# A change to a kernel

A Trainium2 kernel in Tile. Each change is traced through the code before it is run; then its result is given, and at the end why.

## The reference

~~~python
import numpy as np
import jax
import jax.numpy as jnp
def _softmax(x, axis=-1):
    return jax.nn.softmax(x, axis=axis)
def _gelu(x):
    return jax.nn.gelu(x, approximate=True)
def _silu(x):
    return jax.nn.silu(x)
def _sigmoid(x):
    return jax.nn.sigmoid(x)
def _layernorm(x, axis=-1, eps=1e-05):
    m = jnp.mean(x, axis=axis, keepdims=True)
    v = jnp.var(x, axis=axis, keepdims=True)
    return (x - m) / jnp.sqrt(v + eps)
def _scatter_add(tgt, idx, src, axis=0):
    return tgt.at[idx].add(src)
def _segment_sum(src, seg, n):
    return jax.ops.segment_sum(src, seg, n)
kernel_name = 'mk_gnn_ffn_d1_gnn_r8_8e7c6c'
def setup_inputs(seed: int=0):
    np.random.seed(seed)
    _w = jnp.asarray
    def _rec_inputs():
        import jax
        import jax.numpy as jnp
        _gk = jax.random.key(seed)
        x = -0.0002117 + 1 * jax.random.normal(jax.random.fold_in(_gk, 1), (6250, 256), jnp.float32)
        src = jax.random.randint(jax.random.fold_in(_gk, 2), (100000,), 0, 6250, jnp.int32)
        dst = jnp.minimum((6250 * jax.random.uniform(jax.random.fold_in(_gk, 3), (100000,)) ** 2.0).astype(jnp.int32), 49999)
        _o = jnp.argsort(dst, stable=True)
        src = src[_o]
        dst = dst[_o]
        edge_attr_2 = jax.random.uniform(jax.random.fold_in(_gk, 11), (100000, 2), jnp.float32, 0.0, 1)
        return (x, src, dst, edge_attr_2)
    x, src, dst, edge_attr_2 = _rec_inputs()
    def _L0_gnn_setup():
        import jax, jax.numpy as jnp
        import numpy as np
        N_NODES = 12500
        N_EDGES = 200000
        IN_FEATS = 256
        OUT_FEATS = 64
        NUM_HEADS = 4
        key = jax.random.key(seed)
        k_h, k_adj, k_dir, k_wf, k_wr, k_af = jax.random.split(key, 6)
        h = jax.random.normal(k_h, (N_NODES, IN_FEATS), dtype=jnp.float32)
        adj = jax.random.randint(k_adj, (2, N_EDGES), 0, N_NODES, dtype=jnp.int64)
        bit = jax.random.randint(k_dir, (N_EDGES,), 0, 2).astype(jnp.float32)
        direction = jnp.stack([bit, 1.0 - bit], axis=1)
        s_w = float(np.sqrt(6.0 / (IN_FEATS + OUT_FEATS)))
        s_a = float(np.sqrt(6.0 / (NUM_HEADS + OUT_FEATS)))
        W_forward = jax.random.uniform(k_wf, (OUT_FEATS, IN_FEATS), jnp.float32, -s_w, s_w)
        W_reverse = jax.random.uniform(k_wr, (OUT_FEATS, IN_FEATS), jnp.float32, -s_w, s_w)
        attn_forward = jax.random.uniform(k_af, (1, NUM_HEADS, OUT_FEATS), jnp.float32, -s_a, s_a)
        return {'h': h, 'adj': adj, 'direction': direction, 'W_forward': W_forward, 'W_reverse': W_reverse, 'attn_forward': attn_forward}
    _L0_gnn_all = _L0_gnn_setup()
    _L0_gnn_in = {k: v for k, v in _L0_gnn_all.items() if k in ('W_forward', 'W_reverse', 'attn_forward')}
    del _L0_gnn_all
    def _L0_ffn_setup():
        import math
        import jax, jax.numpy as jnp
        import numpy as np
        CAPACITY_FACTOR = 1.25
        key = jax.random.key(seed)
        ks = jax.random.split(key, 5)
        B, L, D, F, E = (8, 1024, 256, 1024, 8)
        h = jax.random.normal(ks[0], (B, L, D), dtype=jnp.float32)
        gate_w = jax.random.normal(ks[1], (D, E), dtype=jnp.float32) * 0.02
        gate_b = jnp.zeros((E,), dtype=jnp.float32)
        w1 = jax.random.normal(ks[2], (E, D, F), dtype=jnp.float32) * (1.0 / math.sqrt(D))
        b1 = jnp.zeros((E, F), dtype=jnp.float32)
        w2 = jax.random.normal(ks[3], (E, F, D), dtype=jnp.float32) * (1.0 / math.sqrt(F))
        b2 = jnp.zeros((E, D), dtype=jnp.float32)
        return {'h': h, 'gate_w': gate_w, 'gate_b': gate_b, 'w1': w1, 'b1': b1, 'w2': w2, 'b2': b2}
    _L0_ffn_all = _L0_ffn_setup()
    _L0_ffn_in = {k: v for k, v in _L0_ffn_all.items() if k in ('gate_w', 'gate_b', 'w1', 'b1', 'w2', 'b2')}
    del _L0_ffn_all
    return {'x': x, 'src': src, 'dst': dst, 'edge_attr_2': edge_attr_2, 'L0_gnn_W_forward': _L0_gnn_in['W_forward'], 'L0_gnn_W_reverse': _L0_gnn_in['W_reverse'], 'L0_gnn_attn_forward': _L0_gnn_in['attn_forward'], 'L0_ffn_gate_w': _L0_ffn_in['gate_w'], 'L0_ffn_gate_b': _L0_ffn_in['gate_b'], 'L0_ffn_w1': _L0_ffn_in['w1'], 'L0_ffn_b1': _L0_ffn_in['b1'], 'L0_ffn_w2': _L0_ffn_in['w2'], 'L0_ffn_b2': _L0_ffn_in['b2']}
def reference(x, src, dst, edge_attr_2, L0_gnn_W_forward, L0_gnn_W_reverse, L0_gnn_attn_forward, L0_ffn_gate_w, L0_ffn_gate_b, L0_ffn_w1, L0_ffn_b1, L0_ffn_w2, L0_ffn_b2):
    import jax
    import jax.numpy as jnp
    def _L0_gnn_ref(h, adj, direction, W_forward, W_reverse, attn_forward):
        import jax, jax.numpy as jnp
        import numpy as np
        N_NODES = 12500
        N_EDGES = 200000
        IN_FEATS = 256
        OUT_FEATS = 64
        NUM_HEADS = 4
        N = h.shape[0]
        H = attn_forward.shape[1]
        h_fwd = h @ W_forward.T
        h_rev = h @ W_reverse.T
        src, dst = (adj[0], adj[1])
        messages = h_fwd[src] * direction[:, 0:1] + h_rev[src] * direction[:, 1:2]
        scores = jnp.einsum('ef,hf->eh', messages, attn_forward[0])
        scores = jax.nn.leaky_relu(scores, negative_slope=0.2)
        exp_scores = jnp.exp(scores - scores.max(axis=0, keepdims=True))
        sum_exp = jax.ops.segment_sum(exp_scores, dst, num_segments=N)
        norm = exp_scores / (sum_exp[dst] + 1e-10)
        outs = [jax.ops.segment_sum(messages * norm[:, hd:hd + 1], dst, num_segments=N) for hd in range(H)]
        out = jnp.stack(outs, axis=1)
        return out.reshape(N, -1)
    def _L0_ffn_ref(h, gate_w, gate_b, w1, b1, w2, b2):
        import math
        import jax, jax.numpy as jnp
        import numpy as np
        CAPACITY_FACTOR = 1.25
        B, L, D = h.shape
        E = gate_w.shape[1]
        T = B * L
        C = max(1, math.ceil(CAPACITY_FACTOR * T / E))
        x = h.reshape(T, D)
        logits = x @ gate_w + gate_b
        probs = jax.nn.softmax(logits, axis=-1)
        idx = jnp.argmax(probs, axis=-1)
        prb = jnp.take_along_axis(probs, idx[:, None], axis=1)[:, 0]
        one_hot = jax.nn.one_hot(idx, E, dtype=jnp.float32)
        pos = (jnp.cumsum(one_hot, axis=0) * one_hot).sum(-1).astype(jnp.int32) - 1
        kept = pos < C
        pos_safe = jnp.where(kept, pos, C)
        buf = jnp.zeros((E, C, D), dtype=h.dtype).at[idx, pos_safe].set(x, mode='drop')
        hmid = jax.nn.relu(jnp.einsum('ecd,edf->ecf', buf, w1) + b1[:, None, :])
        ybuf = jnp.einsum('ecf,efd->ecd', hmid, w2) + b2[:, None, :]
        pos_g = jnp.minimum(pos, C - 1)
        y_tok = ybuf[idx, pos_g] * (prb * kept)[:, None]
        y = y_tok.reshape(B, L, D)
        y = jnp.nan_to_num(y, nan=0.0, posinf=10000.0, neginf=-10000.0)
        return y
    edge_index = jnp.stack([src, dst])
    x = x + _L0_gnn_ref(_layernorm(x, axis=-1), edge_index, edge_attr_2, L0_gnn_W_forward, L0_gnn_W_reverse, L0_gnn_attn_forward)
    x = x + _L0_ffn_ref(_layernorm(x, axis=-1)[None], L0_ffn_gate_w, L0_ffn_gate_b, L0_ffn_w1, L0_ffn_b1, L0_ffn_w2, L0_ffn_b2)[0]
    return x
~~~

## The kernel

This version passes the check below. Parts that the changes do not touch are left out, as marked.

~~~python
from contextlib import ExitStack
import concourse.bass as bass
import concourse.tile as tile
from concourse import mybir
from concourse._compat import with_exitstack
from concourse.masks import make_identity
F32 = mybir.dt.float32
I32 = mybir.dt.int32
AF = mybir.ActivationFunctionType
OP = mybir.AluOpType
AX = mybir.AxisListType
P = 128
# ... lines 13 to 31 left out
):
    nc = tc.nc
    N, D = x.shape
    NE = src.shape[0]
    _, H, O = attn.shape
    E, _, FF = w1.shape
    DC, FC = D // P, FF // P
    EPS = 1e-5
    CAP = max(1, -((-5 * N) // (4 * E)))
    CH = 7
    NT = -(-N // P)
    NCK = NT // CH
# ... lines 44 to 53 left out
    ACC = H * O + H
# ... lines 55 to 57 left out
    NSLOT = E * CAP
    const = ctx.enter_context(tc.tile_pool(name="const", bufs=1))
    wpool = ctx.enter_context(tc.tile_pool(name="wexp", bufs=2))
    dram = ctx.enter_context(tc.tile_pool(name="dram", bufs=1, space=bass.MemoryType.DRAM))
    ident = const.tile([P, P], F32, name="ident")
    make_identity(nc, ident)
    before = const.tile([P, P], F32, name="before")
# ... lines 65 to 75 left out
    zeros = const.tile([P, 1024], F32, name="zeros")
# ... lines 77 to 79 left out
    nc.gpsimd.affine_select(out=big, in_=big, compare_op=OP.is_gt, fill=-1e30, base=P - 1,
                            pattern=[[0, 1]], channel_multiplier=-1)
    node_tab = dram.tile([N, ROW], F32, name="node_tab")
    tabs = [dram.tile([TROWS, ACC], F32, name=f"tab{k}") for k in range(NTAB)]
    buf = dram.tile([NSLOT + NT * P, D], F32, name="buf")
    ybuf = dram.tile([NSLOT + 1, D], F32, name="ybuf")
# ... lines 86 to 92 left out
    def load_nodes(t, c):
        r0 = c * CH * P
# ... lines 95 to 98 left out
        r1 = (NT - 1) * P
        nc.sync.dma_start(t[:, :CH - 1, :], x[r0:r1, :].rearrange("(n p) d -> p n d", p=P))
        nc.sync.dma_start(t[:LAST, CH - 1, :], x[r1:N, :])
    def store_nodes(to, t, c):
        r0 = c * CH * P
# ... lines 104 to 106 left out
        r1 = (NT - 1) * P
# ... lines 108 to 129 left out
    with tc.tile_pool(name="p1", bufs=2) as p1, \
            tc.tile_pool(name="ps1", bufs=2, space=bass.MemoryType.PSUM) as ps1:
# ... lines 132 to 166 left out
    ep = edges.enter_context(tc.tile_pool(name="edges", bufs=1))
# ... lines 168 to 187 left out
    nc.gpsimd.iota(tri, pattern=[[0, 1]], base=TRASH, channel_multiplier=1)
# ... lines 189 to 196 left out
    with tc.tile_pool(name="p2", bufs=4) as p2:
        for g, (j0, j1) in enumerate(groups):
            n = j1 - j0
            gt = p2.tile([P, G, ROW], F32, name="gt")
            for j in range(j0, j1):
                nc.gpsimd.indirect_dma_start(
                    out=gt[:, j - j0, :], out_offset=None, in_=node_tab,
                    in_offset=bass.IndirectOffsetOnAxis(ap=srci[:, j:j + 1], axis=0))
# ... lines 205 to 218 left out
    with tc.tile_pool(name="p3", bufs=2) as p3, \
            tc.tile_pool(name="ps3", bufs=2, space=bass.MemoryType.PSUM) as ps3:
# ... lines 221 to 227 left out
        for g, (j0, j1) in enumerate(groups):
# ... lines 229 to 264 left out
            for i in range(n):
# ... lines 266 to 269 left out
                nc.gpsimd.indirect_dma_start(
                    out=tabs[(j0 + i) % NTAB],
                    out_offset=bass.IndirectOffsetOnAxis(ap=idx[:, i:i + 1], axis=0),
                    in_=r, in_offset=None, compute_op=OP.add)
    edges.close()
    late = ctx.enter_context(tc.tile_pool(name="late", bufs=1))
    x2 = [late.tile([P, CH, D], F32, name=f"x2_{c}") for c in range(NCK)]
# ... lines 277 to 284 left out
    nc.sync.dma_start(gb, bass.AP(tensor=gate_b.tensor, offset=gate_b.offset, ap=[[0, P], [1, E]]))
# ... lines 286 to 289 left out
    base = late.tile([P, E], F32, name="base")
    nc.vector.tensor_scalar(base, rank, -float(CAP), float(CAP * E), op0=OP.mult, op1=OP.add)
    ij = late.tile([P, NT], I32, name="ij")
    nc.gpsimd.iota(ij, pattern=[[P, NT]], base=NSLOT, channel_multiplier=1)
    own = late.tile([P, NT], F32, name="own")
# ... lines 295 to 298 left out
    with tc.tile_pool(name="p4", bufs=2) as p4, \
            tc.tile_pool(name="ps4", bufs=2, space=bass.MemoryType.PSUM) as ps4:
        for c in range(NCK):
            n0, n1 = c * CH, (c + 1) * CH
            r0 = n0 * P
# ... lines 304 to 318 left out
            h = p4.tile([P, CH, D], F32, name="h2", bufs=3)
# ... lines 320 to 342 left out
            prob = p4.tile([P, CH], F32, name="prob")
# ... lines 344 to 360 left out
            has = p4.tile([P, CH], F32, name="has")
# ... lines 362 to 370 left out
            for n in range(CH):
                put = nc.gpsimd.indirect_dma_start(
                    out=buf,
                    out_offset=bass.IndirectOffsetOnAxis(ap=to_put[:, n0 + n:n0 + n + 1], axis=0),
# ... lines 375 to 378 left out
    with tc.tile_pool(name="p5", bufs=2) as p5, \
            tc.tile_pool(name="ps5", bufs=2, space=bass.MemoryType.PSUM) as ps5:
# ... lines 381 to 387 left out
        nc.sync.dma_start(b2b, bass.AP(tensor=b2.tensor, offset=b2.offset, ap=[[0, P], [D, E], [1, D]]))
        half = -(-CAP // 2)
        spans = [(0, half), (half, CAP)]
        rows = [(r, min(r + P, CAP)) for r in range(0, CAP, P)]
        for e in range(E):
# ... lines 393 to 397 left out
            for q in range(0, len(rows), 2):
                pt = ps5.tile([P, DC, 2 * P], F32, name="pt5")
                for i, (a, b) in enumerate(rows[q:q + 2]):
                    xe = p5.tile([P, D], F32, name="xe", bufs=8)
# ... lines 402 to 420 left out
                py = ps5.tile([P, D], F32, name="py")
# ... lines 422 to 431 left out
    with tc.tile_pool(name="p6", bufs=2) as p6:
        for c in range(NCK):
            t = p6.tile([P, CH, D], F32, name="yt")
            for n in range(CH):
                j = c * CH + n
                yg = p6.tile([P, D], F32, name="yg", bufs=4)
                nc.gpsimd.indirect_dma_start(
                    out=yg, out_offset=None, in_=ybuf,
                    in_offset=bass.IndirectOffsetOnAxis(ap=to_get[:, j:j + 1], axis=0))
                nc.scalar.activation(t[:, n, :], yg, AF.Copy, scale=weight[:, j:j + 1])
            fin = p6.tile([P, CH, D], I32, name="fin")
# ... lines 443 to 466 left out
):
    nc = tc.nc
    N, D = x.shape
    NE = src.shape[0]
    _, H, O = attn.shape
    E, _, FF = w1.shape
    DC, FC = D // P, FF // P
    EPS = 1e-5
    CAP = max(1, -((-5 * N) // (4 * E)))
    CH = 7
    NT = -(-N // P)
    NCK = NT // CH
# ... lines 479 to 482 left out
    ACC = H * O + H
    ET = -(-NE // P)
    EFULL = NE // P
    EREST = NE - EFULL * P
    EB = -(-ET // P)
    GB = 12
    def tiles_of(n, sign):
        u = (n / N) ** 0.5
# ... lines 491 to 500 left out
    TROWS = N + P - 1
    PASS = (256, 256, 256, 256)
    NP = len(PASS)
    SM = max(PASS)
    OFF = [sum(PASS[:p]) for p in range(NP + 1)]
    TOT = OFF[NP]
    NSLOT = E * TOT
    CK = 4
    chunks = [list(range(t, min(t + CK, NT))) for t in range(1, NT, CK)] + [[0]]
# ... lines 510 to 512 left out
    flags = ctx.enter_context(tc.tile_pool(name="flags", bufs=1))
    bad_i = flags.tile([1, 1], I32, name="bad_i")
    dram = ctx.enter_context(tc.tile_pool(name="dram", bufs=1, space=bass.MemoryType.DRAM))
    node_tab = dram.tile([N, ROW], F32, name="node_tab")
# ... lines 517 to 523 stand in the diff
    wpool = fast.enter_context(tc.tile_pool(name="wexp", bufs=2))
    ident = const.tile([P, P], F32, name="ident")
    make_identity(nc, ident)
    upto = const.tile([P, P], F32, name="upto")
    nc.gpsimd.memset(upto, 1.0)
    nc.gpsimd.affine_select(out=upto, in_=upto, compare_op=OP.is_ge, fill=0.0, base=0,
                            pattern=[[1, P]], channel_multiplier=-1)
    first_row = const.tile([P, P], F32, name="first_row")
    nc.gpsimd.memset(first_row, 1.0)
    nc.gpsimd.affine_select(out=first_row, in_=first_row, compare_op=OP.is_ge, fill=0.0, base=0,
                            pattern=[[0, P]], channel_multiplier=-1)
# ... lines 535 to 538 left out
    zeros = const.tile([P, 1024], F32, name="zeros")
    nc.vector.memset(zeros, 0.0)
    no_edge = const.tile([P, 1], F32, name="no_edge")
    nc.gpsimd.memset(no_edge, 0.0)
    nc.gpsimd.affine_select(out=no_edge, in_=no_edge, compare_op=OP.is_ge, fill=-1e30,
                            base=EREST - 1, pattern=[[0, 1]], channel_multiplier=-1)
    iq = const.tile([P, P], I32, name="iq")
    nc.gpsimd.iota(iq, pattern=[[1, P]], base=0, channel_multiplier=0)
    lane = const.tile([P, P], F32, name="lane")
    nc.vector.tensor_copy(lane, iq)
    def load_nodes(t, tiles):
        n, r0 = len(tiles), tiles[0] * P
        if tiles[-1] < NT - 1:
            nc.sync.dma_start(t, x[r0:r0 + n * P, :].rearrange("(n p) d -> p n d", p=P))
            return
        nc.vector.memset(t[96:P, n - 1, :], 0.0)
        r1 = (NT - 1) * P
        nc.sync.dma_start(t[:, :n - 1, :], x[r0:r1, :].rearrange("(n p) d -> p n d", p=P))
        nc.sync.dma_start(t[:LAST, n - 1, :], x[r1:N, :])
    def store_nodes(to, t, tiles):
        n, r0 = len(tiles), tiles[0] * P
# ... lines 560 to 562 left out
        r1 = (NT - 1) * P
# ... lines 564 to 588 left out
    with tc.tile_pool(name="p1", bufs=2) as p1, \
            tc.tile_pool(name="ps1", bufs=2, space=bass.MemoryType.PSUM) as ps1:
# ... lines 591 to 607 left out
        for c in range(NCK):
            xt = p1.tile([P, CH, D], F32, name="xt", bufs=3)
            tiles = list(range(c * CH, (c + 1) * CH))
# ... lines 611 to 623 left out
    ep = edges.enter_context(tc.tile_pool(name="edges", bufs=1))
# ... lines 625 to 635 left out
    with tc.tile_pool(name="pi", bufs=1) as pi, \
            tc.tile_pool(name="psi", bufs=2, space=bass.MemoryType.PSUM) as psi:
# ... lines 638 to 668 left out
    with tc.tile_pool(name="psf", bufs=1, space=bass.MemoryType.PSUM) as psf:
# ... lines 670 to 686 left out
    for tile_, g0, g1 in lasts:
        nc.vector.tensor_tensor(carry_from[:, g0:g1], tile_, high[:, g0:g1], OP.is_equal)
    base_f = pp.tile([1, NG], F32, name="base_f")
    nc.vector.tensor_scalar(base_f, begin[0:1, :], 0.0, float(N - 1), op0=OP.max, op1=OP.min)
    nc.vector.tensor_copy(base_i, base_f)
    t0 = pp.tile([P, ET], F32, name="t0")
    nc.vector.tensor_scalar(t0[:, 0:HEAD], local[:, 0:HEAD], float(P - 1), None, op0=OP.subtract)
# ... lines 694 to 699 left out
    nc.vector.tensor_scalar(wrong[:, 2:3], wrong[:, 2:3], float(WROWS), None, op0=OP.is_gt)
# ... lines 701 to 705 left out
    nc.vector.tensor_scalar(wrong[0:1, 4:5], wrong[0:1, 4:5], 0.0, None, op0=OP.is_le)
    nc.vector.tensor_scalar(wrong[:, 5:6], starts[:, 0:1], float(P - 1), None, op0=OP.is_gt)
    ready = []
    nr = 0
    for tiles in chunks[:-1]:
        top = min((tiles[-1] + 1) * P, N)
        g = next((g for g, (i0, i1) in enumerate(groups) if i0 >= tiles_of(top, 1)), NG)
        if g < NG:
            nc.vector.tensor_scalar(t0[:, nr:nr + 1], starts[:, g:g + 1], float(top), None, op0=OP.is_lt)
            nr += 1
# ... lines 716 to 723 stand in the diff
    order = [(i, min(i + GB, TOP)) for i in range(HEAD, TOP, GB)]
    if TOP < ET:
        order.append((TOP, ET))
# ... lines 727 to 735 left out
    nc.scalar.dma_start(gb, bass.AP(tensor=gate_b.tensor, offset=gate_b.offset, ap=[[0, P], [1, E]]))
    b2b = ep.tile([P, E, D], F32, name="b2b")
    nc.scalar.dma_start(b2b, bass.AP(tensor=b2.tensor, offset=b2.offset, ap=[[0, P], [D, E], [1, D]]))
    b1t = ep.tile([P, E * FC], F32, name="b1t")
    with tc.tile_pool(name="pb1", bufs=1) as pb1, \
            tc.tile_pool(name="psb", bufs=1, space=bass.MemoryType.PSUM) as psb:
        b1n = pb1.tile([E * FC, P], F32, name="b1n")
# ... lines 743 to 746 left out
        ii = pb1.tile([P, NT], I32, name="ii")
        nc.gpsimd.iota(ii[:, :E], pattern=[[-1, E]], base=E, channel_multiplier=0)
        rank = ep.tile([P, E], F32, name="rank")
# ... lines 750 to 755 stand in the diff
        nc.vector.tensor_scalar(valid, own, float(NSLOT + N), None, op0=OP.is_lt)
    base = ep.tile([P, E], F32, name="base")
    nc.vector.tensor_scalar(base, rank, -float(TOT), float(TOT * E), op0=OP.mult, op1=OP.add)
    carry = ep.tile([P, E], F32, name="carry")
    nc.vector.memset(carry, 0.0)
# ... lines 761 to 766 stand in the diff
    place = ep.tile([P, NT], F32, name="place")
    prob = ep.tile([P, NT], F32, name="prob")
    slot = ep.tile([P, NT], F32, name="slot")
    weight = ep.tile([P, NT], F32, name="weight")
    to_get = ep.tile([P, NT], I32, name="to_get")
    to_put = ep.tile([P, NT], I32, name="to_put")
    tinies = ep.tile([P, len(chunks), H], F32, name="tinies")
# ... lines 774 to 783 stand in the diff
        def turn(b, k0, k1):
            o = P + H + b % 2 * (2 + H) * GB
            return fixed[:, o + k0 * GB:o + k1 * GB]
# ... lines 787 to 791 left out
        def term(to, nb, got):
            top = p4.tile([P, H], F32, name="top_s")
# ... lines 794 to 796 left out
            over = p4.tile([P, H], F32, name="over_s", bufs=2)
            nc.vector.tensor_reduce(over, pm, AX.X, OP.max)
            nc.vector.tensor_sub(over, over, shift)
            nc.vector.tensor_scalar(to, over, SPREAD, None, op0=OP.min)
            nc.scalar.activation(to, to, AF.Exp)
            yield 0.0
            nc.vector.tensor_scalar(to, to, 1e-10, None, op0=OP.mult)
            got.append(over)
        gts, vs = {}, {}
        pool_work = []
        def gathers(b):
            i0, i1 = order[b]
            gts[b] = p2.tile([P, GB, ROW], F32, name="gt", bufs=3)
            for i in range(i0, i1):
                nc.gpsimd.indirect_dma_start(
                    out=gts[b][:, i - i0, :], out_offset=None, in_=node_tab,
                    in_offset=bass.IndirectOffsetOnAxis(ap=srci[:, i:i + 1], axis=0))
                if (i - i0) % 2 == 1 and pool_work:
                    pool_work.pop(0)()
# ... lines 816 to 860 left out
        taken = {"released": 0, "passes": 0, "before": None, "pv": None}
        def windows(b, half):
# ... lines 863 to 874 left out
            if a0 == g0:
                taken["pv"] = ps2.tile([P, ACC], F32, name="pv", bufs=2)
            pv = taken["pv"]
            for i in range(a0, a1):
                if g and i == g1 - 1:
                    nc.tensor.matmul(pv[0:1, :], carry_from[:, g - 1:g], taken["before"], start=False, stop=False)
# ... lines 881 to 883 left out
            r = p2.tile([P, ACC], F32, name="r", bufs=3)
            nc.scalar.copy(r, pv)
            if g is None:
                nc.sync.dma_start(sums_b, r)
                return
            row = nc.values_load(base_i[0:1, g:g + 1], engines=(mybir.EngineType.SP,), min_val=0,
                                 max_val=N - 1, skip_runtime_bounds_check_because="clamped")
            nr = P if g == NG - 1 else WROWS
            nc.sync.dma_start(sums[bass.ds(row, nr), :], r[:nr, :])
            taken["before"] = vl if a1 == i1 else v[:, a1 - 1 - i0, :]
        def wide(a, k):
            return a.unsqueeze(2).to_broadcast([P, k, E])
        def every(a, k):
            return a.unsqueeze(1).to_broadcast([P, k, E])
        def route(c, p):
# ... lines 899 to 905 stand in the diff
            if n0 == 0:
                part_b = p4.tile([P, 1, ACC], F32, name="part_b")
                nc.sync.dma_start(part_b, sums_b[0:P, :].rearrange("(n p) a -> p n a", p=P))
# ... lines 909 to 913 left out
            den = p4.tile([P, CK, H], F32, name="den")[:, :k, :]
            nc.vector.tensor_scalar(den, part[:, :, H * O:ACC], 0.0, 3e38, op0=OP.is_equal, op1=OP.mult)
# ... lines 916 to 919 left out
            attn_out = part[:, :, 0:H * O].rearrange("p n (h o) -> p n h o", h=H)
            nc.vector.tensor_mul(attn_out, attn_out, den.unsqueeze(3).to_broadcast([P, k, H, O]))
            nc.vector.tensor_add(x2, x2, part[:, :, 0:H * O])
# ... lines 923 to 929 stand in the diff
                kk = min(2, k - n)
                pt = ps2.tile([P, 2, DC, P], F32, name="pt", tag="acc", bufs=3)
                for q in range(kk):
                    for d in range(DC):
                        nc.tensor.transpose(pt[:, q, d, :], h[:, n + q, d * P:(d + 1) * P], ident)
                ht = p4.tile([P, 2, DC, P], F32, name="ht", bufs=2)
                nc.scalar.copy(ht[:, :kk], pt[:, :kk])
                hts.append(ht)
            yield 0.43 * k
            pl = ps2.tile([P, CK, E], F32, name="pl", tag="acc", bufs=3)
# ... lines 940 to 944 left out
            lg = p4.tile([P, CK, E], F32, name="lg")[:, :k, :]
            nc.vector.tensor_add(lg, pl[:, :k, :], every(gb, k))
            top = p4.tile([P, CK], F32, name="top")[:, :k]
            nc.vector.tensor_reduce(top, lg, AX.X, OP.max)
            hot = hots[:, n0:n1, :]
            nc.vector.tensor_tensor(hot, lg, wide(top, k), OP.is_equal)
            nc.vector.tensor_mul(hot, hot, every(rank, k))
            first = p4.tile([P, CK], F32, name="first")[:, :k]
            nc.vector.tensor_reduce(first, hot, AX.X, OP.max)
            nc.vector.tensor_tensor(hot, hot, wide(first, k), OP.is_equal)
            if n1 == NT:
                nc.vector.tensor_mul(hot, hot, wide(valid[:, n0:n1], k))
            nc.vector.tensor_sub(lg, lg, wide(top, k))
            ex = p4.tile([P, CK, E], F32, name="ex")[:, :k, :]
            nc.scalar.activation(ex, lg, AF.Exp)
            pre = ps2.tile([P, 2, CK, E], F32, name="pre", tag="acc", bufs=3)
# ... lines 961 to 963 left out
            cum = p4.tile([P, CK, E], F32, name="cum")[:, :k, :]
            if n0 == 0:
                nc.vector.tensor_scalar(carry, carry, float(CAP), None, op0=OP.min)
                nc.vector.tensor_copy(head_n, pre[:, 1, 0, :])
# ... lines 968 to 970 left out
            nc.vector.tensor_add(cum, cum, pre[:, 0, :k])
            nc.vector.tensor_mul(cum, cum, hot)
# ... lines 973 to 978 stand in the diff
            has = p4.tile([P, CK], F32, name="has")[:, :k]
            if n0 == 0:
                nc.vector.tensor_copy(has, valid[:, n0:n1])
            else:
                nc.vector.scalar_tensor_tensor(has, place[:, n0:n1], float(CAP), valid[:, n0:n1],
                                               op0=OP.is_le, op1=OP.mult)
            tmp = p4.tile([P, CK], F32, name="tmp")[:, :k]
            nc.vector.tensor_sub(tmp, slot[:, n0:n1], own[:, n0:n1])
            nc.vector.tensor_mul(tmp, tmp, has)
            nc.vector.tensor_add(tmp, tmp, own[:, n0:n1])
            nc.vector.tensor_scalar(to_put[:, n0:n1], tmp, 0.0, float(NSLOT + NT * P - 1),
                                    op0=OP.max, op1=OP.min)
            def put(n):
# ... lines 992 to 998 stand in the diff
                    tc.declare_no_dep(ins.ins, other.ins, reason="rows of an earlier pass")
                puts.append(ins)
            todo.extend(lambda n=n: put(n) for n in range(k))
        def begin_pass(p):
            nc.vector.tensor_sub(lead, base, done)
            nc.vector.tensor_scalar(lead, lead, float(OFF[p] - 1), None, op0=OP.add)
        def end_pass(p):
            nc.vector.tensor_scalar(kept, carry, float(CAP), None, op0=OP.min)
            if p == NP - 1:
                nc.vector.tensor_copy(kept, carry)
            nc.vector.tensor_sub(late_by[:, p, :], kept, done)
            nc.vector.tensor_scalar(late_by[:, p, :], late_by[:, p, :], float(OFF[p]), float(OFF[min(p + 2, NP)]),
# ... lines 1011 to 1018 stand in the diff
                nc.sync.dma_start(w1s[i], w1[jobs[i][1]].rearrange("(c p) f -> p c f", p=P))
        def fetch_w2(i):
            if i < len(jobs):
                w2s[i] = wpool.tile([P, FC, D], F32, name="w2t")
                nc.sync.dma_start(w2s[i], w2[jobs[i][1]].rearrange("(c p) d -> p c d", p=P))
        def fetch_rows(i):
            if i < len(jobs) and i not in xs and jobs[i][0] < taken["released"]:
                p, e = jobs[i]
                S = PASS[p]
# ... lines 1028 to 1034 stand in the diff
            xT = p5.tile([P, DC, SM], F32, name="xT", bufs=1)
            for j0 in range(0, S // P, 2):
                k = min(2, S // P - j0)
                px = ps2.tile([P, DC, 2 * P], F32, name="px")[:, :, :k * P]
                for j in range(k):
                    for d in range(DC):
                        nc.tensor.transpose(px[:, d, j * P:(j + 1) * P], xe[:, j0 + j, d * P:(d + 1) * P], ident)
                nc.scalar.copy(xT[:, :, j0 * P:(j0 + k) * P], px)
                yield xT
        behind = []
        def outputs(py, i, j0, k):
            p, e = jobs[i]
            S = PASS[p]
            J = S // P
            a = e * TOT + OFF[p]
            y = p5.tile([P, 2, D], F32, name="y")[:, :k, :]
            nc.vector.tensor_add(y, py, b2b[:, e, :].unsqueeze(1).to_broadcast([P, k, D]))
# ... lines 1052 to 1060 stand in the diff
            cost = next(ffn, None)
            for job in late:
                outputs(*job)
            return cost
        def experts():
# ... lines 1066 to 1069 left out
            for i, (p, e) in enumerate(jobs):
                S = PASS[p]
                J = S // P
                FB = 512 // S
                while taken["released"] <= p:
# ... lines 1075 to 1079 left out
                w1t, w2t = w1s.pop(i), w2s.pop(i)
                hf = p5.tile([P, FC, SM], F32, name="hf", bufs=1)
                for f0 in range(0, FC, FB):
                    ph = ps2.tile([P, FB, S], F32, name="ph", tag="acc", bufs=3)
                    for f in range(f0, f0 + FB):
                        for d in range(DC):
                            nc.tensor.matmul(ph[:, f - f0, :], w1t[:, d, f * P:(f + 1) * P], xT[:, d, :S],
                                             start=(d == 0), stop=(d == DC - 1))
                    for f in range(f0, f0 + FB):
                        nc.scalar.activation(hf[:, f, :S], ph[:, f - f0, :], AF.Relu,
                                             bias=b1t[:, e * FC + f:e * FC + f + 1])
                    yield 0.85 * FB * J
# ... lines 1092 to 1095 left out
                for j0 in range(0, J, 2):
# ... lines 1097 to 1100 left out
                    py = ps2.tile([P, 2, D], F32, name="py", tag="acc", bufs=3)[:, :k, :]
# ... lines 1102 to 1107 left out
                    behind.append((py, i, j0, k))
                    yield 3.4
                fetch_w2(i + 2)
        def settle(n0, n1):
            k = n1 - n0
            has = p4.tile([P, NT], F32, name="has_l")[:, :k]
            if n0 > EARLY:
                t = p4.tile([P, NT, E], F32, name="cnt_l")[:, :k, :]
                nc.vector.tensor_mul(t, hots[:, n0:n1, :], every(head_n, k))
                nc.vector.tensor_reduce(has, t, AX.X, OP.add)
                nc.vector.tensor_add(has, has, place[:, n0:n1])
                nc.vector.scalar_tensor_tensor(has, has, float(CAP), valid[:, n0:n1], op0=OP.is_le, op1=OP.mult)
            else:
                nc.vector.tensor_copy(has, valid[:, n0:n1])
            nc.vector.tensor_mul(weight[:, n0:n1], prob[:, n0:n1], has)
            nc.vector.scalar_tensor_tensor(has, slot[:, n0:n1], -float(NSLOT), has, op0=OP.add, op1=OP.mult)
            nc.vector.tensor_scalar(has, has, 0.0, -float(NSLOT), op0=OP.min, op1=OP.max)
            nc.vector.tensor_scalar(to_get[:, n0:n1], has, float(NSLOT), None, op0=OP.add)
        fetched = []
        def fetch_outputs(tiles):
            k, n0 = len(tiles), tiles[0]
            yg = p6.tile([P, 2, D], F32, name="yg", bufs=3)[:, :k, :]
            for n in range(k):
                nc.gpsimd.indirect_dma_start(
                    out=yg[:, n, :], out_offset=None, in_=ybuf,
                    in_offset=bass.IndirectOffsetOnAxis(ap=to_get[:, n0 + n:n0 + n + 1], axis=0))
            xr = p6.tile([P, 2, D], F32, name="xr")[:, :k, :]
            nc.sync.dma_start(xr, x2_d[n0 * P:(n0 + k) * P, :].rearrange("(n p) d -> p n d", p=P))
            fetched.append((tiles, yg, xr))
        def finish():
            tiles, yg, xr = fetched.pop(0)
# ... lines 1139 to 1149 stand in the diff
        routing, todo = [], []
        ffn = experts()
        held = []
# ... lines 1153 to 1156 left out
        def routes_of(c):
# ... lines 1158 to 1160 left out
            if chunks[c][-1] == LASTS[next_p]:
                end_pass(next_p)
                wait_pass.append(next_p)
                next_p += 1
                if next_p < NP:
                    begin_pass(next_p)
                yield 0.0
        def step_routing(k):
            nonlocal credit
            for _ in range(k):
                while routing:
                    cost = next(routing[0], None)
                    if cost is None:
                        routing.pop(0)
# ... lines 1175 to 1177 left out
        def step_experts(share):
            nonlocal credit
            credit = min(credit + share, share)
            while credit > 0 and b > 12:
                cost = step_ffn()
                if cost is None:
# ... lines 1184 to 1187 left out
        started = {}
        for b in range(NB + 1):
            for p in [p for p, at in started.items() if b >= at]:
# ... lines 1191 to 1198 stand in the diff
            if b:
                windows(b - 1, 0)
            step_experts(SHARE / 2)
# ... lines 1202 to 1207 left out
            while next_c < len(chunks) and done_at[next_c] < b:
                routing.append(routes_of(next_c))
# ... lines 1210 to 1214 left out
            if b + 3 < NB:
                gathers(b + 3)
            if not pool_work and not held and not todo:
# ... lines 1218 to 1223 stand in the diff
                step_ffn()
        for put in pool_work + held + todo:
            put()
        taken["released"] = NP
        last = [0] + [t for t in LASTS[:-1]] + [NT - 1]
        fetch = []
        for q in range(NP):
            tiles = list(range(last[q] + 1, last[q + 1] + 1))
            fetch.append([tiles[i:i + 2] for i in range(0, len(tiles), 2)])
        fetch[-1].append([0])
# ... lines 1234 to 1258 stand in the diff
            pass
        over = got[0]
        near = p4.tile([P, len(chunks), H], F32, name="near")
        nc.vector.tensor_sub(near, tiny.unsqueeze(1).to_broadcast([P, len(chunks), H]), tinies)
        nc.vector.scalar_tensor_tensor(near, least, 2.0 ** -20, near, op0=OP.mult, op1=OP.subtract)
        bad = p4.tile([P, 5], F32, name="bad")
        nc.vector.tensor_reduce(bad[:, 0:1], near.rearrange("p c h -> p (c h)"), AX.X, OP.min)
        nc.vector.tensor_scalar(bad[:, 0:1], bad[:, 0:1], 0.0, 0.0, op0=OP.is_ge, op1=OP.is_equal)
        nc.vector.tensor_reduce(bad[:, 1:2], over, AX.X, OP.max)
        nc.vector.tensor_scalar(bad[:, 1:2], bad[:, 1:2], SPREAD, 0.0, op0=OP.is_le, op1=OP.is_equal)
        nc.vector.tensor_reduce(bad[:, 2:3], wrong, AX.X, OP.max)
        nc.vector.tensor_reduce(bad[:, 3:4], late_by[:, 0:NP, :].rearrange("p k e -> p (k e)"), AX.X, OP.max)
        nc.vector.tensor_reduce(bad[:, 4:5], bad[:, 0:4], AX.X, OP.max)
# ... lines 1272 to 1277 stand in the diff
                           skip_runtime_bounds_check_because="a count over 128 partitions")
    with tc.If(bad_v > 0):
        general_path(tc, x, src, dst, edge_attr, w_fwd, w_rev, attn, gate_w, gate_b, w1, b1, w2, b2, out)
# ... lines 1281 to 1283 left out
def kernel(**inputs):
# ... lines 1285 to 1291 left out
    for name in _INS:
        a = _np.ascontiguousarray(inputs[name])
        arrays[f"in_{name}_dram"] = a
        args.append(nc.dram_tensor(f"in_{name}_dram", a.shape, _mybir.dt.from_np(a.dtype), kind="ExternalInput").ap())
    for i, (shape, dtype) in enumerate(_OUTS):
        dt = _mybir.dt.from_np(_np.dtype(dtype))
        args.append(nc.dram_tensor(f"out_{i}_dram", shape, dt, kind="ExternalOutput").ap())
# ... lines 1299 to 1303 left out
~~~

## The check

Each version is built for the chip and then run in the instruction-level simulator with its race detector on. The run must end, and the outputs must be finite and agree with the reference within bounds. A version can fail by a data race, a semaphore race, a deadlock, NaN or inf, wrong values, a read of memory that it has not written, or a refusal by the build. The simulator fills memory that was never written with NaN and refuses most reads of bytes that still belong to an earlier tile. Tile gives a tile its slot at its first write; tiles of one tag take their slots in the order in which the code first writes them, while other ready work may be reordered; a deadlock over slots is found when the kernel is built.

## Change 1, to the kernel above

~~~diff
--- before.py
+++ after.py
@@ -517,7 +517,8 @@
     sums = dram.tile([TROWS, ACC], F32, name="sums")
     sums_b = dram.tile([P, ACC], F32, name="sums_b")
     x2_d = dram.tile([NT * P, D], F32, name="x2_d")
-    buf = dram.tile([NSLOT + NT * P, D], F32, name="buf")
+    BW = 2 * D + 2
+    buf = dram.tile([NSLOT + NT * P, BW], F32, name="buf")
     ybuf = dram.tile([NSLOT + 1, D], F32, name="ybuf")
     fast = ctx.enter_context(ExitStack())
     const = fast.enter_context(tc.tile_pool(name="const", bufs=1))
@@ -716,8 +717,17 @@
         ready.append(g)
     nc.vector.tensor_reduce(wrong[:, 6:7], t0[:, 0:nr], AX.X, OP.max)
     prep.close()
-    def clear(t, r):
-        nc.sync.dma_start(t[r:r + 512, :].rearrange("(p n) d -> p (n d)", n=4), zeros)
+    def clear(r):
+        nc.sync.dma_start(buf[r:r + 512, 0:D].rearrange("(p n) d -> p n d", n=4),
+                          zeros.rearrange("p (n d) -> p n d", n=4))
+    def clear_last(e):
+        r0, r1 = e * TOT + OFF[NP - 2], (e + 1) * TOT
+        J = (r1 - r0) // P
+        nc.sync.dma_start(ybuf[r0:r1, :].rearrange("(p n) d -> p (n d)", n=J), zeros[:, 0:J * D])
+        r0 = e * TOT + OFF[NP - 1]
+        J = (r1 - r0) // P
+        nc.sync.dma_start(buf[r0:r1, D:BW].rearrange("(p n) k -> p n k", n=J),
+                          zeros[:, 0:J * (D + 2)].rearrange("p (n k) -> p n k", k=D + 2))
     nc.sync.dma_start(sums[N:TROWS, :], zeros[0:TROWS - N, 0:ACC])
     nc.sync.dma_start(sums[0:P, :], zeros[:, 0:ACC])
     nc.sync.dma_start(ybuf[NSLOT:NSLOT + 1, :], zeros[0:1, :D])
@@ -750,6 +760,10 @@
         nc.vector.tensor_copy(rank, ii[:, :E])
         ij = pb1.tile([P, NT], I32, name="ij")
         nc.gpsimd.iota(ij, pattern=[[P, NT]], base=NSLOT, channel_multiplier=1)
+        il = pb1.tile([P, PASS[NP - 1] // P], I32, name="il")
+        nc.gpsimd.iota(il, pattern=[[1, PASS[NP - 1] // P]], base=1, channel_multiplier=PASS[NP - 1] // P)
+        nth = ep.tile([P, PASS[NP - 1] // P], F32, name="nth")
+        nc.vector.tensor_copy(nth, il)
         own = ep.tile([P, NT], F32, name="own")
         nc.vector.tensor_copy(own, ij)
         valid = ep.tile([P, NT], F32, name="valid")
@@ -761,6 +775,7 @@
     kept = ep.tile([P, E], F32, name="kept")
     done = ep.tile([P, E], F32, name="done")
     nc.vector.memset(done, 0.0)
+    room = ep.tile([P, E], F32, name="room")
     lead = ep.tile([P, E], F32, name="lead")
     head_n = ep.tile([P, E], F32, name="head_n")
     hots = ep.tile([P, NT, E], F32, name="hots")
@@ -774,10 +789,11 @@
     least = ep.tile([P, len(chunks), H], F32, name="least")
     late_by = ep.tile([P, 2 * NP + 1, E], F32, name="late_by")
     puts, x_loads = [], []
-    with tc.tile_pool(name="p2", bufs=2) as p2, tc.tile_pool(name="p4", bufs=1) as p4, \
-            tc.tile_pool(name="p5", bufs=2) as p5, tc.tile_pool(name="p6", bufs=2) as p6, \
+    with tc.tile_pool(name="p4", bufs=1) as p4, tc.tile_pool(name="p5", bufs=2) as p5, \
             tc.tile_pool(name="ps2", bufs=1, space=bass.MemoryType.PSUM) as ps2, \
-            tc.manual_schedule():
+            tc.manual_schedule(), ExitStack() as last_pools:
+        edge_pools = ExitStack()
+        p2 = edge_pools.enter_context(tc.tile_pool(name="p2", bufs=2))
         fixed = ps2.tile([P, P + H + 2 * (2 + H) * GB], F32, name="fixed")
         nc.vector.tensor_copy(fixed[:, 0:P], lane)
         lane_p, shift_p = fixed[:, 0:P], fixed[:, P:P + H]
@@ -899,7 +915,9 @@
             tiles = chunks[c]
             k, n0 = len(tiles), tiles[0]
             n1, r0 = n0 + k, n0 * P
-            x2 = p4.tile([P, CK, D], F32, name="x2")[:, :k, :]
+            hx = p4.tile([P, CK, BW], F32, name="hx", bufs=2)[:, :k, :]
+            h, x2 = hx[:, :, 0:D], hx[:, :, D:2 * D]
+            nc.vector.tensor_scalar(hx[:, :, 2 * D], own[:, n0:n1], float(1 - NSLOT), None, op0=OP.add)
             load_nodes(x2, tiles)
             part = p4.tile([P, CK, ACC], F32, name="part")[:, :k, :]
             nc.sync.dma_start(part, sums[r0:r0 + k * P, :].rearrange("(n p) a -> p n a", p=P))
@@ -923,7 +941,6 @@
             nc.sync.dma_start(x2_d[r0:r0 + k * P, :].rearrange("(n p) d -> p n d", p=P), x2)
             mv, sd = moments(p4, x2, k)
             yield 0.0
-            h = p4.tile([P, CK, D], F32, name="h2", bufs=2)[:, :k, :]
             normalized(p4, h, x2, mv, sd, k)
             hts = []
             for n in range(0, k, 2):
@@ -973,6 +990,7 @@
             nc.vector.tensor_reduce(place[:, n0:n1], cum, AX.X, OP.add)
             nc.vector.tensor_reduce(prob[:, n0:n1], ex, AX.X, OP.add)
             nc.vector.reciprocal(prob[:, n0:n1], prob[:, n0:n1])
+            nc.vector.tensor_copy(hx[:, :, 2 * D + 1], prob[:, n0:n1])
             nc.vector.tensor_mul(ex, hot, every(lead, k))
             nc.vector.tensor_reduce(slot[:, n0:n1], ex, AX.X, OP.add)
             nc.vector.tensor_add(slot[:, n0:n1], slot[:, n0:n1], place[:, n0:n1])
@@ -992,7 +1010,7 @@
                 ins = nc.gpsimd.indirect_dma_start(
                     out=buf,
                     out_offset=bass.IndirectOffsetOnAxis(ap=to_put[:, n0 + n:n0 + n + 1], axis=0),
-                    in_=h[:, n, :], in_offset=None)
+                    in_=hx[:, n, :], in_offset=None)
                 for other in puts:
                     tc.declare_no_dep(ins.ins, other.ins, reason="each token has a row of its own")
                 for other in x_loads:
@@ -1011,8 +1029,10 @@
                                     op0=OP.add, op1=OP.is_gt)
             nc.vector.tensor_scalar(done, done, float(PASS[p]), None, op0=OP.add)
             nc.vector.tensor_tensor(done, done, kept, OP.min)
+            if p == NP - 2:
+                nc.vector.tensor_scalar(room, done, -1.0, float(CAP), op0=OP.mult, op1=OP.add)
         jobs = [(p, e) for p in range(NP) for e in range(E)]
-        w1s, w2s, xs = {}, {}, {}
+        w1s, w2s, xs, xm = {}, {}, {}, {}
         def fetch_w1(i):
             if i < len(jobs):
                 w1s[i] = wpool.tile([P, DC, FF], F32, name="w1t")
@@ -1028,7 +1048,10 @@
                 J = S // P
                 a = e * TOT + OFF[p]
                 xs[i] = p5.tile([P, SM // P, D], F32, name="xe", bufs=3)[:, :J, :]
-                x_loads.append(nc.sync.dma_start(xs[i], buf[a:a + S, :].rearrange("(p j) d -> p j d", j=J)))
+                x_loads.append(nc.sync.dma_start(xs[i], buf[a:a + S, 0:D].rearrange("(p j) d -> p j d", j=J)))
+                if p == NP - 1:
+                    xm[i] = p6.tile([P, J, D + 2], F32, name="xm", bufs=E)
+                    x_loads.append(nc.sync.dma_start(xm[i], buf[a:a + S, D:BW].rearrange("(p j) d -> p j d", j=J)))
         def columns(i):
             S = PASS[jobs[i][0]]
             xe = xs.pop(i)
@@ -1052,9 +1075,35 @@
             up = p5.tile([P, 2, D], F32, name="up", bufs=1)[:, :k, :]
             nc.vector.tensor_scalar(up, y, 0.0, None, op0=OP.max)
             nc.vector.scalar_tensor_tensor(y, y, 0.0, up, op0=OP.min, op1=OP.add)
-            nc.sync.dma_start(ybuf[a:a + S, :].rearrange("(p j) d -> p j d", j=J)[:, j0:j0 + k, :], y)
+            if p < NP - 1:
+                nc.sync.dma_start(ybuf[a:a + S, :].rearrange("(p j) d -> p j d", j=J)[:, j0:j0 + k, :], y)
+            else:
+                scatters.append((last_outputs(y, xm[i], e), xm[i]))
             if e == E - 1 and j0 + k == J:
                 taken["passes"] = p + 1
+        scatters = []
+        def last_outputs(y, xe, e):
+            J = PASS[NP - 1] // P
+            number, pr = xe[:, :, D], xe[:, :, D + 1]
+            w = p6.tile([P, J], F32, name="w_l")
+            nc.vector.tensor_scalar(w, nth, room[:, e:e + 1], None, op0=OP.is_le)
+            nc.vector.scalar_tensor_tensor(w, number, float(P), w, op0=OP.is_le, op1=OP.max)
+            nc.vector.tensor_mul(w, w, pr)
+            to = p6.tile([P, J], F32, name="to_f")
+            nc.vector.tensor_scalar(to, number, 0.0, float(2 * N), op0=OP.is_equal, op1=OP.mult)
+            row = p6.tile([P, J], I32, name="row_l", bufs=E)
+            nc.vector.scalar_tensor_tensor(row, number, -1.0, to, op0=OP.add, op1=OP.add)
+            for j in range(J):
+                nc.scalar.activation(y[:, j, :], y[:, j, :], AF.Copy, scale=w[:, j:j + 1])
+            nc.vector.tensor_add(xe[:, :, 0:D], xe[:, :, 0:D], bounded(y, J))
+            return row
+        def bounded(y, k):
+            fin = p6.tile([P, 2, D], I32, name="fin")[:, :k, :]
+            nc.vector.tensor_scalar(fin, y, 0.0, 0.0, op0=OP.mult, op1=OP.is_equal)
+            o = p6.tile([P, 2, D], F32, name="o")[:, :k, :]
+            nc.vector.tensor_scalar(o, y, 1e4, -1e4, op0=OP.min, op1=OP.max)
+            nc.vector.copy_predicated(o, fin, y)
+            return o
         def step_ffn():
             late = behind[:]
             del behind[:]
@@ -1139,11 +1188,7 @@
             k, n0 = len(tiles), tiles[0]
             for n in range(k):
                 nc.scalar.activation(yg[:, n, :], yg[:, n, :], AF.Copy, scale=weight[:, n0 + n:n0 + n + 1])
-            fin = p6.tile([P, 2, D], I32, name="fin", bufs=1)[:, :k, :]
-            nc.vector.tensor_scalar(fin, yg, 0.0, 0.0, op0=OP.mult, op1=OP.is_equal)
-            o = p6.tile([P, 2, D], F32, name="o", bufs=1)[:, :k, :]
-            nc.vector.tensor_scalar(o, yg, 1e4, -1e4, op0=OP.min, op1=OP.max)
-            nc.vector.copy_predicated(o, fin, yg)
+            o = bounded(yg, k)
             nc.vector.tensor_add(o, o, xr)
             store_nodes(out, o, tiles)
         SHARE = 10.0
@@ -1191,8 +1236,9 @@
                 taken["released"] = p + 1
                 del started[p]
             if b < NSLOT // 512:
-                clear(buf, 512 * b)
-                clear(ybuf, 512 * b)
+                clear(512 * b)
+            if b < E:
+                clear_last(b)
             if b < NB:
                 messages(b)
             step_routing(1)
@@ -1218,6 +1264,8 @@
                 for p in wait_pass:
                     started[p] = b + 3
                 del wait_pass[:]
+        edge_pools.close()
+        p6 = last_pools.enter_context(tc.tile_pool(name="p6", bufs=2))
         while routing:
             step_routing(1)
             for _ in range(2):
@@ -1234,25 +1282,7 @@
         settle(1, EARLY + 1)
         settle(EARLY + 1, NT)
         settle(0, 1)
-        work, pieces, counted = [], 0, 0
-        while step_ffn() is not None or behind:
-            while counted < taken["passes"] - 1:
-                work += fetch[counted]
-                counted += 1
-            pieces += 1
-            if pieces % 3 == 0:
-                if len(fetched) > 1 or fetched and not work:
-                    finish()
-                if work:
-                    fetch_outputs(work.pop(0))
-        for q in range(counted, NP - 1):
-            work += fetch[q]
-        for tiles in work + fetch[NP - 1]:
-            if len(fetched) > 1:
-                finish()
-            fetch_outputs(tiles)
-        while fetched:
-            finish()
+        nc.vector.tensor_sub(room, room, head_n)
         tiny = p4.tile([P, H], F32, name="tiny_all")
         got = []
         for _ in term(tiny, NB, got):
@@ -1272,6 +1302,39 @@
         pb_ = ps2.tile([P, 1], F32, name="pb_", tag="acc", bufs=3)
         nc.tensor.matmul(pb_, ones, bad[:, 4:5], start=True, stop=True)
         nc.vector.tensor_copy(bad_i, pb_[0:1, :])
+        def write_last():
+            rows, xe = scatters.pop(0)
+            for j in range(PASS[NP - 1] // P):
+                ins = nc.gpsimd.indirect_dma_start(
+                    out=out, out_offset=bass.IndirectOffsetOnAxis(ap=rows[:, j:j + 1], axis=0),
+                    in_=xe[:, j, 0:D], in_offset=None, bounds_check=N - 1, oob_is_err=False)
+                for other in written:
+                    tc.declare_no_dep(ins.ins, other.ins, reason="each token has a row of its own")
+                written.append(ins)
+        work, written, pieces, counted = [], [], 0, 0
+        while step_ffn() is not None or behind:
+            while counted < min(taken["passes"] - 1, NP - 2):
+                work += fetch[counted]
+                counted += 1
+            if taken["passes"] == NP - 1 and counted == NP - 2:
+                work += fetch[NP - 2] + fetch[NP - 1]
+                counted = NP
+            pieces += 1
+            if pieces % 2 == 0:
+                if len(fetched) > 1 or fetched and not work:
+                    finish()
+                if work:
+                    fetch_outputs(work.pop(0))
+            if counted == NP and not work and not fetched:
+                while scatters:
+                    write_last()
+        while work or fetched:
+            if len(fetched) > 1 or not work:
+                finish()
+            if work:
+                fetch_outputs(work.pop(0))
+        while scatters:
+            write_last()
     edges.close()
     fast.close()
     bad_v = nc.values_load(bad_i[0:1, 0:1], min_val=0, max_val=P,
~~~

### Trace

1. The diff in order.
- `buf` rows widen from 256 to `BW = 514`.
- `clear` now covers only columns 0:D of `buf`. `clear_last(e)` zeroes `ybuf` for passes 2 and 3, and `buf` columns 256:514 for pass 3.
- `nth`, `il` and `room` are new tiles.
- Pools: p2 sits alone in `edge_pools`. p6 opens after it closes.
- `route`: `hx` [P,4,514] with bufs=2 replaces `x2` and `h2`. It gains a token-number column and a probability column.
- `put` writes whole `hx` rows.
- `end_pass(NP-2)` writes `room`.
- `fetch_rows` adds `xm` for pass 3.
- `outputs` sends pass 3 to `last_outputs`, which feeds `scatters`. `bounded` is split out.
- Tail: the flag computation moves before the last expert loop, and pass-3 results scatter straight into `out`.

2. Sizes. N=6250, NT=49, CAP=977, TOT=1024, NSLOT=8192, OFF=[0,256,512,768,1024]. In `clear`, 512 rows give [128,4,256] on both sides, 16 calls, covering rows 0 to 8191. In `clear_last(0)`, the `ybuf` part takes rows 512:1024, J=4, 1024 zeros per partition. The `buf` part takes rows 768:1024, J=2, `zeros[:, 0:516]` viewed as [P,2,258]. For e=7 the rows are 7680:8192 and 7936:8192. All fit.

3. Is any unwritten byte of `buf` read? The `xs` load takes columns 0:D, cleared everywhere. The `xm` load takes D:BW of rows e*1024+768 up to e*1024+1024, exactly what `clear_last` zeroes. Passes 0 to 2 never read D:BW. Closed.

4. `ybuf` is no longer cleared for passes 0 and 1. Does a gather meet it unwritten? `counted < min(taken["passes"] - 1, NP - 2)` first holds at passes=2. By then `outputs` has stored all 256 rows of every expert for passes 0 and 1. Passes 2 and 3 were zeroed for b<8, and row NSLOT has its own zero store. Even a gather taken as a read of all of `ybuf` finds written bytes.

5. `hx` contents. `own` is NSLOT + 128n + p, so the number column is token+1 (token 0 gives 1, token 6249 gives 6250), exact in fp32. `x2` receives the attention sum before h is normalized. The prob column is copied after `reciprocal`. `todo` gets the puts afterwards, so a put carries finished columns. An untouched slot has number 0, prob 0, x2 0. The row length of 514 matches `buf`.

6. `hx` is first written at the start of `route`, where `h2` was first written after yields. Can DVE stall for ever on the slot of chunk c-2? The old `h2`, also bufs=2, needed the same puts in the same generator. The new point is earlier by the few yields before `normalized`. A full `route(c-1)` still lies between, and `gathers` emits up to 6 puts per batch against 4 per chunk. At the tail a chunk spans roughly 2.7 batches. The lines moving `todo` to `held` and `pool_work` are left out, and the last batches issue no gathers, so this stays a residual risk and not a shown cycle.

7. Are the views legal? `hx[:, :, D:2 * D]` steps 514 elements in dim 1 and keeps partitions in dim 0. In `load_nodes`, `t[96:P, n - 1, :]` and the DMAs accept that step. The bodies of `moments` and `normalized` are left out. They already receive a three-dimensional view with k, and nothing printed flattens it.

8. Slot arithmetic. `lead` = base - done + OFF[p] - 1, so a pass-3 token sits at 1-based place `place - done`. `nth` is 1 + 2p + j, matching `"(p j) d -> p j d", j=J`. The final keep test is place + head_n <= 977. `room` = 977 - done, then minus `head_n`, giving the same inequality. Which `done`? It is taken in `end_pass(2)` after the min with `kept`, the value `begin_pass(3)` reads. A token spilled from pass 2 into pass 3 implies kept > done+256, so `done` grew by 256 and the places agree.

9. Tile 0: numbers 1..128 satisfy `is_le` 128 and `OP.max` forces weight 1, as `settle(0, 1)` keeps all valid ones. An empty row also gets 1, multiplied by prob 0. Its row is -1 + 12500 = 12499, above `bounds_check=N - 1`, with `oob_is_err=False`. Token 6249 gives row 6249, in range.

10. Output coverage. At passes=3, `work += fetch[NP - 2] + fetch[NP - 1]`. Their pass-3 tokens read zero from `ybuf`, so `out` first gets x2. The scatter then replaces it with x2 + bounded(w*y). Pass-2 tokens are already stored. `late_by` flags anything later than one pass, so fetch[0] and fetch[1] never need pass 3. A token dropped by the late head count gets w=0 and x2 stays. Values agree with the reference.

11. Is the scatter ordered after plain stores to `out`? `write_last` runs only once `work` and `fetched` are empty, or after the final loop. Only scatter pairs carry `declare_no_dep`, so the scatter-to-store dependency remains. Tokens hold distinct rows, and rows out of bounds are dropped. The Trainium skill's DMA page asks for unique indices within one DMA; only dropped ones repeat. Closed.

12. Could an `x_loads` entry of pass 3 be exempted wrongly against a put? `taken["released"] = NP` comes after all remaining puts are issued. No put is created later, so the pass-3 loads keep their dependencies on every put.

13. Pools. p6 names are used by `fetch_rows` only for p=3 and by outputs fetched in the tail, after p6 exists. p2 is the newest SBUF pool when closed. `windows` for the last batch runs inside the b loop. `xm` and `row_l` have bufs=8 for 8 pending scatters, so none waits on itself. `w_l` and `to_f` are consumed at once.

14. Space. The `hx` change adds 4160 bytes over x2 plus h2, while old p6 (14336 bytes) leaves the edge phase. New p6 is about 35 KiB and takes the room of p2. The printed `gt` has 3 buffers of 12 rows of `ROW` = 136 floats and `v` holds GB rows of 260 floats, so p2 is larger. No tight total appears.

15. Moved flag code: `pb_` takes an `acc` bank while a `py` may be in `behind`. The next `ph` may need the bank of `py`, whose reader is the DVE add in `outputs`. That add does not depend on `ph`, and DVE and TensorE are separate streams, so no cycle. `late_by`, `wrong` and `tinies` are complete by then. In the loop, passes rises to 3 and stays for eight jobs, so the equality test cannot be skipped.

16. Operands: `number` and `pr` are strided fp32 SBUF reads; `row` is an int32 write of exact integers. `room[:, e:e+1]` is a [P,1] scalar. The activation scale is [P,1]. All are SBUF and legal.

17. Weighing: no certain fault was found. The riskiest new access is the scatter into `out` over rows already stored, closed by `if counted == NP and not work and not fetched` with the undeclared dependency kept. The remaining doubt is the earlier `hx` slot demand and the unprinted helpers. The forecast is a pass.

Verdict before the run: it passes the check (chance of passing: 77 in 100).

### Result

The version passed the check. It also gave the right result on a Trainium2 chip.

## Why change 1 passed

A near version produced NaN or inf:

~~~text
NonfiniteError: buf_65 has 25600 nan elements, 38.759689922480625%
~~~

From that version to this one:

~~~diff
--- before.py
+++ after.py
@@ -727,6 +727,6 @@
         r0 = e * TOT + OFF[NP - 1]
         J = (r1 - r0) // P
-        nc.sync.dma_start(buf[r0:r1, 2 * D:BW].rearrange("(p n) k -> p n k", n=J),
-                          zeros[:, 0:2 * J].rearrange("p (n k) -> p n k", k=2))
+        nc.sync.dma_start(buf[r0:r1, D:BW].rearrange("(p n) k -> p n k", n=J),
+                          zeros[:, 0:J * (D + 2)].rearrange("p (n k) -> p n k", k=D + 2))
     nc.sync.dma_start(sums[N:TROWS, :], zeros[0:TROWS - N, 0:ACC])
     nc.sync.dma_start(sums[0:P, :], zeros[:, 0:ACC])
~~~

The most fragile place is the last-pass load `xm[i]`, which reads `buf[a:a + S, D:BW]` for all 256 slots of an expert. Puts fill only the slots that tokens take. `clear(r)` zeroes only columns `0:D`, so every other byte must come from `clear_last`, whose `buf[r0:r1, D:BW]` covers the 258 columns that `xm` reads, over rows 768 to 1023 of each expert.

The near version zeroed only `2 * D:BW`, the token number and probability. In an empty slot the x2 columns 256 to 511 then stayed NaN.

The message fits. 25600 NaN at 38.7597% gives 66048 elements, which is 128 x 2 x 258, the shape of `xm`. 25600 is 100 x 256, so 100 empty slots each lacked 256 columns. That `buf_65` is `buf`, read by an `xm` load, is likely; the message names no source line.

Such rows would not have been stored: number 0 makes row 12499, beyond `bounds_check=N - 1`. The checker still stops at NaN in the tile. The deciding rule, that memory never written is NaN, comes from the stated check.

`ybuf` loses its clear for passes 0 and 1 safely, since every row of those passes is stored before `fetch[0]` is added at `passes` = 2. The scatters into `out` follow the plain stores, because only scatter pairs are exempted by `declare_no_dep`.

The trace in hindsight. The forecast was right. Step 3 decided it: it matched the `xm` load to the bytes `clear_last` zeroes, the very lines in which the near version differs. Recounted: 16 `clear` calls, 4160 bytes more for `hx`, 14336 bytes for the old p6, row 12499 for an empty slot.

Step 6 rested on left-out lines that move `todo` onward. Step 7 rested on the unseen `moments` and `normalized`. Step 14 rested on `v` and `ROW`, whose definitions are not printed. The pass settles the `hx` slot demand, the acceptance of the strided views and the space for this build.

To carry over. When a scratch row gains columns and only occupied rows are written, compare the cleared column range with the widest later load of empty rows, even if those rows are dropped at the final store.
